# A change to a kernel

A Trainium2 kernel in raw Bass. Each change is traced through the code before it is run; then its result is given, and at the end why.

## The inputs

The reference program's inputs, by name, type and shape:

~~~text
x: float32 [8, 256, 256]
ctx_1024: float32 [8, 77, 256]
mask_Bx1xSxS2_ff1: float32 [8, 1, 256, 77]
g_xattn: float32 [1]
g_ffn: float32 [1]
L0_xattn_wq_w: float32 [256, 256]
L0_xattn_wq_b: float32 [256]
L0_xattn_wk_w: float32 [256, 256]
L0_xattn_wk_b: float32 [256]
L0_xattn_wv_w: float32 [256, 256]
L0_xattn_wv_b: float32 [256]
L0_xattn_wo_w: float32 [256, 256]
L0_xattn_wo_b: float32 [256]
L0_ffn_router_w: float32 [256, 4]
L0_ffn_router_b: float32 [4]
L0_ffn_w1: float32 [4, 256, 1024]
L0_ffn_w3: float32 [4, 256, 1024]
L0_ffn_w2: float32 [4, 1024, 256]
~~~

## The kernel

This version passes the check below. Parts that the changes do not touch are left out, as marked.

~~~python
from contextlib import ExitStack
import numpy as np
import concourse.bass as bass
from concourse import mybir
from concourse.alu_op_type import AluOpType as ALU
ACT = mybir.ActivationFunctionType
F32 = mybir.dt.float32
F32R = mybir.dt.float32r
AX = mybir.AxisListType
P = 128
B, SQ, D = 8, 256, 256
SK = 77
H, DH = 16, 16
E, F = 4, 1024
T = B * SQ
NT = T // P
QT = SQ // P
DC = D // P
HG = H // DC
GK = HG * SK
BK = 4 * SK
NC = -(-GK // P)
ROWS = [min(P, GK - c * P) for c in range(NC)]
HEAD0 = [c * P // SK for c in range(NC)]
VH = DH + 1
WIDTH = [((c * P + ROWS[c] - 1) // SK - HEAD0[c] + 1) * VH for c in range(NC)]
VC = max(WIDTH)
NS = 2 * QT
FC = F // P
TC = 512
NTC = T // TC
WN = (2 * DC * F + FC * D)
PW = 512
NPC = WN // PW
EARLY = NPC - B
MASKED = 1e9
EPS = 1e-5
def constants():
    row = np.arange(NC * P)
    ident = np.eye(P, dtype=np.float32)
    head_rows = (np.arange(P)[:, None] // DH == np.arange(HG)[None]).astype(np.float32)
    owner = np.zeros((P, NC, VC), np.float32)
    for c in range(NC):
        rows, cols = c * P + np.arange(ROWS[c])[:, None], HEAD0[c] * VH + np.arange(WIDTH[c])[None]
        owner[:ROWS[c], c, :WIDTH[c]] = rows // SK == cols // VH
    spread = (row[None] % SK == np.arange(SK)[:, None]).astype(np.float32)
    tie = (np.arange(E)[None, :] < np.arange(E)[:, None]).astype(np.float32).reshape(1, E * E)
    tie = np.repeat(tie, P, 0)
    return {"ident": ident, "head_rows": head_rows, "owner": owner.reshape(P, NC * VC), "spread": spread, "tie": tie}
def flamingo_block(nc, x, ctx_in, mask, g_xattn, g_ffn, wq, bq, wk, bk, wv, bv, wo, bo,
                   rw, rb, w1, w3, w2, ident_in, head_rows_in, owner_in, spread_in, tie_in, out):
    with ExitStack() as keep:
        def sb(name, shape, dt=F32, stack=keep):
            return stack.enter_context(nc.sbuf_tensor(name, shape, dt))
        def sem(name):
            return keep.enter_context(nc.semaphore(name))
# ... lines 57 to 68 left out
        att = ExitStack()
        maskt = sb("maskt", [P, NT, SK], stack=att)
        ctxs = stage[0:SK].rearrange("p i n -> p (i n)").rearrange("p (b d) -> p b d", b=B)
        ctxT = sb("ctxT", [P, DC, B * SK], stack=att)
        kT = sb("kT", [P, DC, B * SK], stack=att)
        vals = sb("vals", [SK, B, H * VH], stack=att)
        wqs = sb("wqs", [P, DC, D], stack=att)
        wks = sb("wks", [P, DC, D], stack=att)
# ... lines 77 to 83 left out
        ident = sb("ident", [P, P], stack=att)
        head_rows = sb("head_rows", [P, HG], stack=att)
        owner = sb("owner", [P, NC, VC], stack=att)
        spread = sb("spread", [SK, NC * P], stack=att)
        half = sb("half", [P, NT], stack=att)
        stats1 = sb("stats1", [P, NT, 6], stack=att)
# ... lines 90 to 94 left out
        mv = sb("mv", [P, QT, 2], stack=att)
        vareps = sb("vareps", [P, QT], stack=att)
        rstd = sb("rstd", [P, QT], stack=att)
        xn = sb("xn", [P, QT, D], stack=att)
        xn2 = sb("xn2", [P, QT, D], stack=att)
        xnT = sb("xnT", [P, DC, SQ], stack=att)
        xn2T = sb("xn2T", [P, DC, SQ], stack=att)
        qT = sb("qT", [P, DC, SQ], stack=att)
        kblock = sb("kblock", [P, DC, HG, SK], stack=att)
        vblock = sb("vblock", [P, NC, B, DC, VC], stack=att)
        score = sb("score", [P, NS, HG, SK], stack=att)
        zero_at = sb("zero_at", [P, HG, SK], stack=att)
        lowest = sb("lowest", [P, 2, HG], stack=att)
        prob = sb("prob", [P, 2, HG * SK], stack=att)
        probT = sb("probT", [P, 2, NC, P], stack=att)
        rden = sb("rden", [P, HG], stack=att)
        av = sb("av", [P, 2, HG, VH], stack=att)
        ctxn = sb("ctxn", [P, QT, H, DH], stack=att)
        ctxnT = sb("ctxnT", [P, DC, SQ], stack=att)
        ps_scores = [att.enter_context(nc.psum_tensor(f"ps_scores{i}", [P, 2, 512], F32)) for i in range(2)]
        ps_probT = att.enter_context(nc.psum_tensor("ps_probT", [P, 2, 512], F32))
        ps_av = att.enter_context(nc.psum_tensor("ps_av", [P, HG, VH], F32))
        ps_misc = att.enter_context(nc.psum_tensor("ps_misc", [P, 512], F32))
        ld_first = sem("ld_first")
        ld_ctx = sem("ld_ctx")
# ... lines 120 to 129 left out
        stat2_step, aggr2_step, stat2_done, rstd2_done, norm2_done = sem("stat2_step"), sem("aggr2_step"), sem("stat2_done"), sem("rstd2_done"), sem("norm2_done")
        xT_done, xT_copied = sem("xT_done"), sem("xT_copied")
        q_done, q_copied = sem("q_done"), sem("q_copied")
        kblock_done = sem("kblock_done")
        vspread_done, vblock_done = sem("vspread_done"), sem("vblock_done")
        ctxT_done, ctxT_copied = sem("ctxT_done"), sem("ctxT_copied")
        biased = sem("biased")
        scores_done, masked, soft_step, shifted, lowered = sem("scores_done"), sem("masked"), sem("soft_step"), sem("shifted"), sem("lowered")
        exp_done, turned, turned_copied = sem("exp_done"), sem("turned"), sem("turned_copied")
        av_done, rden_done, av_copied, ctx_done = sem("av_done"), sem("rden_done"), sem("av_copied"), sem("ctx_done")
# ... lines 140 to 147 left out
        def piece(e, k):
            m, q = divmod(k, 4)
            if m < 2:
                c, h = divmod(q, 2)
                return (w1, w3)[m][e:e + 1, c * P:(c + 1) * P, h * PW:(h + 1) * PW].rearrange("o p n -> p o n")
            return w2[e, 2 * q * P:2 * (q + 1) * P, :].rearrange("(c p) n -> p c n", p=P)
        def load_piece(eng, e, k, place):
            src = piece(e, k)
            eng.dma_start(stage[:, place].rearrange("p (c n) -> p c n", c=src.shape[1]), src).then_inc(staged[place], 16)
        def wide(ap, n):
            return ap.unsqueeze(1).to_broadcast([ap.shape[0], n, ap.shape[1]])
        with nc.Block() as block:
            @block.sync
            def _(sp):
# ... lines 162 to 174 left out
                sp.wait_ge(ctx_turned, DC)
                for k in range(EARLY):
                    load_piece(sp, 0, k, k)
                for b in range(B):
                    sp.wait_ge(w_lo_done[0], b + 1)
                    load_piece(sp, 0, EARLY + b, 0)
            @block.scalar
            def _(act):
# ... lines 183 to 188 left out
                for dst, src in ((bvs[:], bv), (bos[:], bo), (rbias[:], rb), (gate_in[:, 0:1], g_xattn), (gate_in[:, 1:2], g_ffn)):
                    act.dma_start(dst, src.unsqueeze(0).to_broadcast([P, src.shape[0]])).then_inc(ld_ctx, 16)
                act.dma_start(tie[:], tie_in.rearrange("p (i j) -> p i j", i=E)).then_inc(ld_ctx, 16)
                act.wait_ge(ld_ctx, LD_CTX)
                act.activation(tanh_g[:], gate_in[:], ACT.Tanh).then_inc(tanh_done, 1)
                def norm(b):
                    if isinstance(b, int) and b < 2:
                        act.wait_ge(mean_off_done, b + 1)
                    if not (isinstance(b, int) and b == 0):
                        act.wait_ge(xT_done, b)
                    for t in range(QT):
                        act.activation(xn[:, t], xall[:, bass.ds(b * QT + t, 1), :].rearrange("p o d -> p (o d)"), ACT.Identity,
                                       bias=mean_off[:, bass.ds(b * QT + t, 1)], scale=rstd1[:, bass.ds(b * QT + t, 1)]).then_inc(norm_done, 1)
                norm(0)
                for g in range(DC):
                    act.wait_ge(keys_done, g + 1)
                    act.activation(kT[:, g, :].rearrange("p (h n) -> p h n", h=2), ps_scores[g][:, :, 0:4 * SK],
                                   ACT.Identity, bias=bks[:, g:g + 1]).then_inc(keys_copied, 1)
                def xT_copy(b):
                    act.wait_ge(xT_done, b + 1)
                    act.copy(xnT[:].rearrange("p c n -> p (c n)"), ps_misc[:]).then_inc(xT_copied, 1)
                def q_copy(b):
                    act.wait_ge(q_done, b + 1)
                    act.activation(qT[:, 0, :], ps_misc[:, 0:SQ], ACT.Identity, bias=bqs[:, 0:1]).then_inc(q_copied, 1)
                    act.activation(qT[:, 1, :], ps_misc[:, SQ:], ACT.Identity, bias=bqs[:, 1:2]).then_inc(q_copied, 1)
                def exponent(b, s, first):
                    n = NS * b + s
                    act.wait_ge(lowered, n + 1)
                    if not (first and s < 2):
                        act.wait_ge(turned, n - 1)
                    act.activation(prob[:, s % 2], score[:, s].rearrange("p h k -> p (h k)"), ACT.Exp, scale=-1.0).then_inc(exp_done, 1)
                def probT_copy(b, s, first):
                    n = NS * b + s
                    act.wait_ge(turned, n + 1)
                    if not (first and s < 2):
                        act.wait_ge(av_done, n - 1)
                    act.copy(probT[:, s % 2, 0:4], ps_probT[:, 0, :].rearrange("p (c n) -> p c n", c=4)).then_inc(turned_copied, 1)
                    act.copy(probT[0:ROWS[4], s % 2, 4], ps_probT[0:ROWS[4], 1, 0:P]).then_inc(turned_copied, 1)
                def av_copy(b, s, first):
                    n = NS * b + s
                    act.wait_ge(av_done, n + 1)
                    if not (first and s < 2):
                        act.wait_ge(ctx_done, n - 1)
                    act.copy(av[:, s % 2], ps_av[:]).then_inc(av_copied, 1)
                def ctxT_copy(b):
                    act.wait_ge(ctxT_done, b + 1)
                    act.copy(ctxnT[:].rearrange("p c n -> p (c n)"), ps_misc[:]).then_inc(ctxT_copied, 1)
                def body(b, first=False, last=False):
                    if not last:
                        norm(b + 1)
                    if not first:
                        av_copy(b - 1, 2, False)
                        probT_copy(b - 1, 3, False)
                    if not last:
                        xT_copy(b + 1)
                    exponent(b, 0, first)
                    if not first:
                        av_copy(b - 1, 3, False)
                    probT_copy(b, 0, first)
                    if not first:
                        ctxT_copy(b - 1)
                    exponent(b, 1, first)
                    av_copy(b, 0, first)
                    probT_copy(b, 1, first)
                    exponent(b, 2, first)
                    if not last:
                        q_copy(b + 1)
                    av_copy(b, 1, first)
                    probT_copy(b, 2, first)
                    exponent(b, 3, first)
                    weights_hi(b + EARLY, 0, b + 2)
                def weights_hi(k, place, turn):
                    act.wait_ge(staged[place], 16 * turn)
                    act.copy(wa_hi[:, bass.ds(k * PW, PW)], stage[:, place]).then_inc(w_hi_done[place], 1)
                for k in range(EARLY):
                    weights_hi(k, k, 1)
                xT_copy(0)
                q_copy(0)
                body(0, first=True)
                with act.Fori(1, B - 1) as b:
                    body(b)
                body(B - 1, last=True)
                av_copy(B - 1, 2, False)
                probT_copy(B - 1, 3, False)
                av_copy(B - 1, 3, False)
                ctxT_copy(B - 1)
                for b in range(B):
                    act.wait_ge(x2T_done, b + 1)
                    if b:
                        act.wait_ge(xlo_done, b)
                        act.wait_ge(lg_done, b)
# ... lines 280 to 283 left out
            def _(pool):
                pool.memset(half[:], -0.5).then_inc(cleared, 1)
                pool.memset(vals[:], 1.0).then_inc(cleared, 1)
                def rsqrt(i, t0, t1):
                    pool.wait_ge(stat_done, i + 1)
                    pool.tensor_tensor(rstd1[:, t0:t1], vareps1[:, t0:t1], half[:, t0:t1], ALU.pow).then_inc(rstd_done, 1)
                def rsqrt2(b):
                    pool.wait_ge(stat2_done, b + 1)
                    if b:
                        pool.wait_ge(norm2_done, 2 * b)
                    pool.tensor_tensor(rstd[:], vareps[:], half[:, 0:QT], ALU.pow).then_inc(rstd2_done, 1)
                def keys(b, g):
                    if not (isinstance(b, int) and b == 0):
                        pool.wait_ge(scores_done, NS * (b - 1) + QT * (g + 1))
                    pool.tensor_tensor(kblock[:, g], wide(kT[:, g, bass.ds(b * SK, SK)], HG),
                                       head_rows[:].unsqueeze(2).to_broadcast([P, HG, SK]), ALU.mult).then_inc(kblock_done, 1)
                def bias_add(b):
                    pool.wait_ge(norm_done, 2 * b + 2)
                    pool.tensor_tensor(xall[:, bass.ds(b * QT, QT), :], xall[:, bass.ds(b * QT, QT), :], wide(bos[:], QT),
                                       ALU.add).then_inc(biased, 1)
                def lower(b, s):
                    pool.wait_ge(shifted, NS * b + s + 1)
                    pool.tensor_tensor(score[:, s], score[:, s], lowest[:, s % 2].unsqueeze(2).to_broadcast([P, HG, SK]),
                                       ALU.subtract).then_inc(lowered, 1)
                def body(b, first=False, last=False):
                    lower(b, 0)
                    if not last:
                        keys(b + 1, 0)
                    lower(b, 1)
                    if not last:
                        bias_add(b + 1)
                    lower(b, 2)
                    if not last:
                        keys(b + 1, 1)
                    lower(b, 3)
                    weights_lo(b + EARLY, 0, b + 2)
                def weights_lo(k, place, turn):
                    cols = bass.ds(k * PW, PW)
                    pool.wait_ge(w_hi_done[place], turn)
                    pool.tensor_tensor(wa_lo[:, cols], stage[:, place], wa_hi[:, cols].bitcast(F32), ALU.subtract).then_inc(w_lo_done[place], 1)
                pool.wait_ge(cleared, 1)
                rsqrt(0, 0, QT)
                pool.wait_ge(keys_copied, 2)
                keys(0, 0)
                keys(0, 1)
                pool.wait_ge(tanh_done, 1)
                pool.tensor_scalar(bos[:], bos[:], tanh_g[:, 0:1], 0.0, ALU.mult, ALU.add).then_inc(bo_ready, 1)
                pool.wait_ge(bo_ready, 1)
                bias_add(0)
                rsqrt(1, QT, NT)
                for k in range(EARLY):
                    weights_lo(k, k, 1)
                body(0, first=True)
                with pool.Fori(1, B - 1) as b:
                    body(b)
                body(B - 1, last=True)
                for b in range(B):
                    rsqrt2(b)
            @block.vector
            def _(dve):
                def wait_apart(signal, value):
                    dve.wait_ge(ld_first, 16 * 2)
                    dve.wait_ge(signal, value)
                def stats_of_x(t0, t1):
                    for t in range(t0, t1):
                        dve.bn_stats(stats1[:, t], xall[:, t]).then_inc(stat_step, 1)
                    dve.wait_ge(stat_step, t1)
                    for t in range(t0, t1):
                        dve.bn_aggr(mv1[:, t], stats1[:, t]).then_inc(aggr_step, 1)
                    dve.wait_ge(aggr_step, t1)
                    dve.tensor_scalar(vareps1[:, t0:t1], mv1[:, t0:t1, 1], EPS, None, ALU.add).then_inc(stat_done, 1)
                def off_mean(i, t0, t1):
                    dve.wait_ge(rstd_done, i + 1)
                    dve.scalar_tensor_tensor(out=mean_off[:, t0:t1], in0=mv1[:, t0:t1, 0], scalar=-1.0, in1=rstd1[:, t0:t1],
                                             op0=ALU.mult, op1=ALU.mult).then_inc(mean_off_done, 1)
                def residual(b):
                    dve.wait_ge(wo_done, b + 1)
                    dve.wait_ge(biased, b + 1)
                    dve.scalar_tensor_tensor(out=xall[:, bass.ds(b * QT, QT), :], in0=ps_misc[:].rearrange("p (t d) -> p t d", t=QT),
                                             scalar=tanh_g[:, 0:1], in1=xall[:, bass.ds(b * QT, QT), :],
                                             op0=ALU.mult, op1=ALU.add).then_inc(x2_done, 1)
                def stat2(b):
# ... lines 366 to 374 left out
                    if not (isinstance(b, int) and b == 0):
                        dve.wait_ge(rstd2_done, b)
                    dve.tensor_scalar(vareps[:], mv[:, :, 1], EPS, None, ALU.add).then_inc(stat2_done, 1)
                def norm2(b):
                    dve.wait_ge(rstd2_done, b + 1)
                    if not (isinstance(b, int) and b == 0):
                        dve.wait_ge(x2T_done, b)
                    for t in range(QT):
                        dve.tensor_scalar(xn2[:, t], xall[:, bass.ds(b * QT + t, 1), :].rearrange("p o d -> p (o d)"),
                                          mv[:, t, 0:1], rstd[:, t:t + 1], ALU.subtract, ALU.mult).then_inc(norm2_done, 1)
                def softmax(b, s, first, fill=()):
                    n = NS * b + s
                    t = s % QT
                    sc = score[:, s]
                    fill = list(fill)
                    def between():
                        if fill:
                            fill.pop(0)()
                    dve.wait_ge(scores_done, n + 1)
                    if not first:
                        dve.wait_ge(exp_done, n + 1 - NS)
                    mk = maskt[:, bass.ds(b * QT + t, 1), :].unsqueeze(2).to_broadcast([P, 2, 4, SK])
                    dve.tensor_tensor(sc.rearrange("p (a h) k -> p a h k", a=2), ps_scores[s % 2][:, :, 0:BK].rearrange("p a (h k) -> p a h k", h=4),
                                      mk, ALU.mult).then_inc(masked, 1)
                    between()
                    dve.wait_ge(masked, n + 1)
                    dve.tensor_scalar(zero_at[:], sc, 0.0, MASKED, ALU.is_equal, ALU.mult).then_inc(soft_step, 1)
                    between()
                    dve.wait_ge(soft_step, 2 * n + 1)
                    dve.tensor_tensor(sc, sc, zero_at[:], ALU.add).then_inc(soft_step, 1)
                    between()
                    dve.wait_ge(soft_step, 2 * n + 2)
                    dve.tensor_reduce(lowest[:, s % 2], sc, AX.X, ALU.min).then_inc(shifted, 1)
                    while fill:
                        between()
                def divide(b, s, first):
                    n = NS * b + s
                    dve.wait_ge(av_copied, n + 1)
                    if not (first and s == 0):
                        dve.wait_ge(ctx_done, n)
                    dve.reciprocal(rden[:], av[:, s % 2, :, DH]).then_inc(rden_done, 1)
                def context(b, s, first):
                    n = NS * b + s
                    g, t = s // QT, s % QT
                    dve.wait_ge(rden_done, n + 1)
                    if not first:
                        dve.wait_ge(ctxT_done, b)
                    dve.tensor_tensor(ctxn[:, t, g * HG:(g + 1) * HG, :], av[:, s % 2, :, 0:DH],
                                      rden[:].unsqueeze(2).to_broadcast([P, HG, DH]), ALU.mult).then_inc(ctx_done, 1)
                def finish(b, s, first):
                    return [lambda: divide(b, s, first), lambda: context(b, s, first)]
                def values(c, i):
                    dve.wait_ge(vspread_done, 2 * c + i + 1)
                    n = WIDTH[c]
                    half_b = slice(i * B // 2, (i + 1) * B // 2)
                    dve.tensor_tensor(vblock[0:ROWS[c], c, half_b, :, 0:n].rearrange("p b g n -> p (b g) n"),
                                      ps_scores[c % 2][0:ROWS[c], i, 0:B * n].rearrange("p (a n) -> p a n", n=n),
                                      wide(owner[0:ROWS[c], c, 0:n], B), ALU.mult).then_inc(vblock_done, 1)
                def split2(b):
                    dve.wait_ge(xhi_done, b + 1)
                    dve.tensor_tensor(xt_lo[:, :, b * SQ:(b + 1) * SQ], xn2T[:], xt_hi[:, :, b * SQ:(b + 1) * SQ].bitcast(F32),
                                      ALU.subtract).then_inc(xlo_done, 1)
                def logit(b):
                    dve.wait_ge(lg_done, b + 1)
                    dve.tensor_tensor(logits[:, bass.ds(b * QT, QT), :], ps_scores[b % 2][:, 1, 0:QT * E].rearrange("p (t e) -> p t e", t=QT),
                                      wide(rbias[:], QT), ALU.add).then_inc(lg_copied, 1)
                def body(b, first=False, last=False):
                    softmax(b, 0, first, [lambda: None, lambda: None] + ([] if first else finish(b - 1, 2, False)))
                    softmax(b, 1, first, [] if first else [lambda: None, lambda: None] + finish(b - 1, 3, False))
                    softmax(b, 2, first, [lambda: None, lambda: None] + finish(b, 0, first))
                    softmax(b, 3, first, [lambda: None, lambda: None] + finish(b, 1, first) + ([] if first else [lambda: residual(b - 1)]))
                dve.wait_ge(ld_first, 16 * 2)
                stats_of_x(0, QT)
                for c in range(DC):
                    dve.wait_ge(ctx_turned, c + 1)
                    dve.tensor_copy(ctxT[:, c, :].rearrange("p (h n) -> p h n", h=2), ps_scores[c][:, :, 0:4 * SK]).then_inc(ctx_copied, 1)
                off_mean(0, 0, QT)
                for i in range(2):
                    dve.wait_ge(vals_done, i + 1)
                    if i == 0:
                        dve.wait_ge(cleared, 2)
                    for j in range(4):
                        dve.tensor_tensor(vals[:, 4 * i + j, :].rearrange("p (h n) -> p h n", n=VH)[:, :, 0:DH],
                                          ps_scores[i][0:SK, j // 2, (j % 2) * D:(j % 2 + 1) * D].rearrange("p (h n) -> p h n", n=DH),
                                          bvs[0:SK, :].rearrange("p (h n) -> p h n", n=DH), ALU.add).then_inc(vals_copied, 1)
                for c in range(NC):
                    for i in range(2):
                        values(c, i)
                dve.wait_ge(tanh_done, 1)
                dve.wait_ge(ld_rest, 16 * 5)
                dve.tensor_scalar(maskt[:], maskt[:], -0.25, None, ALU.mult).then_inc(mask_ready, 1)
                stats_of_x(QT, NT)
                dve.wait_ge(mask_ready, 1)
                off_mean(1, QT, NT)
                body(0, first=True)
                with dve.Fori(1, B - 1) as b:
                    body(b)
                body(B - 1, last=True)
                for s in (2, 3):
                    divide(B - 1, s, False)
                    context(B - 1, s, False)
                residual(B - 1)
                for b in range(B):
                    stat2(b)
                    norm2(b)
                    if b:
                        split2(b - 1)
                        logit(b - 1)
                split2(B - 1)
                logit(B - 1)
            @block.tensor
            def _(pe):
                def turn_x(b, first):
                    pe.wait_ge(norm_done, 2 * b + 2)
                    if not (isinstance(b, int) and b == 0):
                        pe.wait_ge(q_copied, 2 * b)
                    if not first:
                        pe.wait_ge(x2_done, b - 2)
                    for c in range(DC):
                        for t in range(QT):
                            mm = pe.transpose(ps_misc[:, c * SQ + t * P:c * SQ + (t + 1) * P], xn[:, t, c * P:(c + 1) * P], ident[:])
                    mm.then_inc(xT_done, 1)
                def project_q(b, first):
                    pe.wait_ge(xT_copied, b + 1)
                    if not first:
                        pe.wait_ge(ctxT_copied, b - 1)
                    for g in range(DC):
                        for c in range(DC):
                            mm = pe.matmul(ps_misc[:, g * SQ:(g + 1) * SQ], wqs[:, c, g * P:(g + 1) * P], xnT[:, c, :],
                                           start=(c == 0), stop=(c == DC - 1))
                    mm.then_inc(q_done, 1)
                def spread_v(c, i):
                    if c >= 2:
                        pe.wait_ge(vblock_done, 2 * (c - 2) + i + 1)
                    for j in range(B // 2):
                        n = WIDTH[c]
                        mm = pe.matmul(ps_scores[c % 2][0:ROWS[c], i, j * 2 * n:(j + 1) * 2 * n].rearrange("p (g n) -> p g n", g=DC),
                                       spread[:, c * P:c * P + ROWS[c]],
                                       vals[:, i * B // 2 + j, :].rearrange("p (g n) -> p g n", g=DC)[:, :, HEAD0[c] * VH:HEAD0[c] * VH + n],
                                       start=True, stop=True)
                    mm.then_inc(vspread_done, 1)
                def scores(b, s, first):
                    g, t = s // QT, s % QT
                    if s == 0:
                        pe.wait_ge(q_copied, 2 * b + 2)
                    if t == 0:
                        pe.wait_ge(kblock_done, 2 * b + g + 1)
                    if not (first and s < 2):
                        pe.wait_ge(masked, NS * b + s - 1)
                    for h in range(2):
                        mm = pe.matmul(ps_scores[s % 2][:, h, 0:BK], qT[:, g, t * P:(t + 1) * P],
                                       kblock[:, g, 4 * h:4 * h + 4].rearrange("p h k -> p (h k)"), start=True, stop=True)
                    mm.then_inc(scores_done, 1)
                def turn_p(b, s, first):
                    pe.wait_ge(exp_done, NS * b + s + 1)
                    if not (first and s == 0):
                        pe.wait_ge(turned_copied, 2 * (NS * b + s))
                    for c in range(NC):
                        o = ps_probT[0:ROWS[c], c // 4, (c % 4) * P:(c % 4 + 1) * P]
                        mm = pe.transpose(o, prob[:, s % 2, c * P:c * P + ROWS[c]], ident[:])
                    mm.then_inc(turned, 1)
                def attend(b, s, first):
                    n, g = NS * b + s, s // QT
                    pe.wait_ge(turned_copied, 2 * (n + 1))
                    if not (first and s == 0):
                        pe.wait_ge(av_copied, n)
                    for c in range(NC):
                        w = WIDTH[c]
                        mm = pe.matmul(ps_av[:].rearrange("p h n -> p (h n)")[:, HEAD0[c] * VH:HEAD0[c] * VH + w], probT[0:ROWS[c], s % 2, c, :],
                                       vblock[0:ROWS[c], c, bass.ds(b, 1), g, 0:w].rearrange("p o n -> p (o n)"),
                                       start=(c == 0), stop=(c == NC - 1), skip_group_check=True)
                    mm.then_inc(av_done, 1)
                def turn_ctx(b, last):
                    pe.wait_ge(ctx_done, NS * (b + 1))
                    if last:
                        pe.wait_ge(x2_done, b)
                    else:
                        pe.wait_ge(xT_copied, b + 3)
                    for g in range(DC):
                        for t in range(QT):
                            mm = pe.transpose(ps_misc[:, g * SQ + t * P:g * SQ + (t + 1) * P],
                                              ctxn[:, t, g * HG:(g + 1) * HG, :].rearrange("p h n -> p (h n)"), ident[:])
                    mm.then_inc(ctxT_done, 1)
                def project_o(b, last):
                    pe.wait_ge(ctxT_copied, b + 1)
                    if not last:
                        pe.wait_ge(q_copied, 2 * (b + 3))
                    for t in range(QT):
                        for g in range(DC):
                            mm = pe.matmul(ps_misc[:, t * D:(t + 1) * D], ctxnT[:, g, t * P:(t + 1) * P], wos[:, g, :],
                                           start=(g == 0), stop=(g == DC - 1))
                    mm.then_inc(wo_done, 1)
                def body(b, first=False, last=False):
                    if not first:
                        turn_p(b - 1, 3, False)
                    scores(b, 1, first)
                    if not last:
                        turn_x(b + 1, first)
                    if not first:
                        attend(b - 1, 3, False)
                    turn_p(b, 0, first)
                    scores(b, 2, first)
                    if not first:
                        turn_ctx(b - 1, last)
                    attend(b, 0, first)
                    turn_p(b, 1, first)
                    scores(b, 3, first)
                    if not last:
                        project_q(b + 1, first)
                    attend(b, 1, first)
                    if not first:
                        project_o(b - 1, last)
                    turn_p(b, 2, first)
                    if not last:
                        scores(b + 1, 0, False)
                    attend(b, 2, first)
                pe.wait_ge(ld_first, 16 * 2)
                pe.wait_ge(ld_ctx, LD_CTX)
                for c in range(DC):
                    for b in range(B):
                        mm = pe.transpose(ps_scores[c][:, b // 4, (b % 4) * SK:(b % 4 + 1) * SK], ctxs[:, b, c * P:(c + 1) * P], ident[0:SK, 0:SK])
                    mm.then_inc(ctx_turned, 1)
                pe.wait_ge(ctx_copied, 2)
                for g in range(DC):
                    for h in range(2):
                        for c in range(DC):
                            mm = pe.matmul(ps_scores[g][:, h, 0:4 * SK], wks[:, c, g * P:(g + 1) * P], ctxT[:, c, h * 4 * SK:(h + 1) * 4 * SK],
                                           start=(c == 0), stop=(c == DC - 1))
                    mm.then_inc(keys_done, 1)
                turn_x(0, True)
                for i in range(2):
                    pe.wait_ge(keys_copied, i + 1)
                    for j in range(4):
                        for c in range(DC):
                            mm = pe.matmul(ps_scores[i][0:SK, j // 2, (j % 2) * D:(j % 2 + 1) * D], ctxT[:, c, (4 * i + j) * SK:(4 * i + j + 1) * SK],
                                           wvs[:, c, :], start=(c == 0), stop=(c == DC - 1))
                    mm.then_inc(vals_done, 1)
                pe.wait_ge(ld_rest, 16 * 5)
                project_q(0, True)
                pe.wait_ge(vals_copied, B)
                for c in range(NC):
                    for i in range(2):
                        spread_v(c, i)
                pe.wait_ge(vblock_done, 2 * NC)
                scores(0, 0, True)
                body(0, first=True)
                with pe.Fori(1, B - 1) as b:
                    body(b)
                body(B - 1, last=True)
                turn_p(B - 1, 3, False)
                attend(B - 1, 3, False)
                turn_ctx(B - 1, True)
                project_o(B - 1, True)
                for b in range(B):
                    if True:
                        pe.wait_ge(norm2_done, 2 * b + 2)
                        for c in range(DC):
                            for t in range(QT):
# ... lines 633 to 652 left out
        ps_g = ffn.enter_context(nc.psum_tensor("ps_g", [P, 2, TC], F32))
        ps_u = ffn.enter_context(nc.psum_tensor("ps_u", [P, 2, TC], F32))
        ps_y = ffn.enter_context(nc.psum_tensor("ps_y", [P, TC // P, D], F32))
# ... lines 656 to 658 left out
        TPC = TC // P
        wsets = ((wa_hi, wa_lo), (wb_hi, wb_lo))
        CF = NTC * FC
        LOADS = NTC - 1
        def w_in(e, m, part):
            return wsets[e % 2][part][:, m * DC * F:(m + 1) * DC * F].rearrange("p (c n) -> p c n", c=DC)
        def w_out(e, part):
            return wsets[e % 2][part][:, 2 * DC * F:].rearrange("p (c n) -> p c n", c=FC)
        def landed(e, j, i):
            return LOADS * e + j + (B + 1 if i == 0 else 1)
        with nc.Block() as block:
            @block.sync
            def _(sp):
                for e in range(E - 1):
                    for j in range(1, NTC):
                        for i in range(4):
                            if True:
                                sp.wait_ge(w_lo_done[i], landed(e, j, i) - 1)
                            load_piece(sp, e + 1, 4 * (j - 1) + i, i)
                for j in range(NTC):
                    sp.wait_ge(y_added, TPC * ((E - 1) * NTC + j + 1))
                    sp.dma_start(out[2 * j:2 * j + 2].rearrange("b (t p) d -> p (b t) d", p=P), xall[:, TPC * j:TPC * (j + 1), :]).then_inc(out_written, 16)
                sp.wait_ge(out_written, 16 * NTC)
            @block.scalar
            def _(act):
                act.wait_ge(rt_step, 2)
                act.activation(rt_p[:], rt_p[:], ACT.Exp).then_inc(rt_exp, 1)
                def step(e, j, f):
                    n = e * CF + j * FC + f
                    act.wait_ge(gate_done, n + 1)
                    if not (isinstance(n, int) and n < 2):
                        act.wait_ge(hid_done, n - 1)
                    act.activation(act_g[:, f % 2], ps_g[:, f % 2], ACT.Silu).then_inc(silu_done, 1)
                    act.wait_ge(hid_done, n + 1)
                    if not (isinstance(n, int) and n < 2):
                        act.wait_ge(y_step, n - 1)
                    act.copy(hid_hi[:, f % 2], hid[:]).then_inc(hid_hi_done, 1)
                def weights_hi(e, j, i):
                    act.wait_ge(staged[i], 16 * landed(e, j, i))
                    act.copy(wsets[(e + 1) % 2][0][:, bass.ds((4 * (j - 1) + i) * PW, PW)], stage[:, i]).then_inc(w_hi_done[i], 1)
                for e in range(E):
                    for f in range(FC):
                        step(e, 0, f)
                    with act.Fori(1, NTC) as j:
                        for f in range(FC):
                            step(e, j, f)
                            if e + 1 < E and f % 2:
                                weights_hi(e, j, f // 2)
            @block.vector
            def _(dve):
                steps = [0]
                def link(ins):
                    steps[0] += 1
                    ins.then_inc(rt_step, 1)
                    dve.wait_ge(rt_step, steps[0])
                def over(ap):
                    return ap.unsqueeze(2).to_broadcast([P, NT, E])
                link(dve.tensor_reduce(rt_s[:], logits[:], AX.X, ALU.max))
                link(dve.tensor_tensor(rt_p[:], logits[:], over(rt_s[:]), ALU.subtract))
                dve.wait_ge(rt_exp, 1)
                link(dve.tensor_reduce(rt_s[:], rt_p[:], AX.X, ALU.add))
                link(dve.reciprocal(rt_s[:], rt_s[:]))
                link(dve.tensor_tensor(rt_p[:], rt_p[:], over(rt_s[:]), ALU.mult))
                other = rt_p[:].unsqueeze(2).to_broadcast([P, NT, E, E])
                own = rt_p[:].unsqueeze(3).to_broadcast([P, NT, E, E])
                link(dve.tensor_tensor(rt_a[:], other, own, ALU.is_equal))
                link(dve.tensor_tensor(rt_a[:], rt_a[:], tie[:].unsqueeze(1).to_broadcast([P, NT, E, E]), ALU.mult))
                link(dve.tensor_tensor(rt_b[:], other, own, ALU.is_gt))
                link(dve.tensor_tensor(rt_a[:], rt_a[:], rt_b[:], ALU.add))
                link(dve.tensor_reduce(gates[:], rt_a[:], AX.X, ALU.add))
                link(dve.tensor_scalar(gates[:], gates[:], 2.0, None, ALU.is_lt))
                link(dve.tensor_tensor(gates[:], gates[:], rt_p[:], ALU.mult))
                link(dve.tensor_reduce(rt_s[:], gates[:], AX.X, ALU.add))
                link(dve.reciprocal(rt_s[:], rt_s[:]))
                link(dve.tensor_scalar(rt_s[:], rt_s[:], tanh_g[:, 1:2], None, ALU.mult))
                link(dve.tensor_tensor(gates[:], gates[:], over(rt_s[:]), ALU.mult))
                def step(e, j, f):
                    n = e * CF + j * FC + f
                    dve.wait_ge(silu_done, n + 1)
                    dve.wait_ge(up_done, n + 1)
                    if not (isinstance(n, int) and n < 1):
                        dve.wait_ge(hid_lo_done, n)
                    dve.tensor_tensor(hid[:], act_g[:, f % 2], ps_u[:, f % 2], ALU.mult).then_inc(hid_done, 1)
                    dve.wait_ge(hid_hi_done, n + 1)
                    dve.tensor_tensor(hid_lo[:, f % 2], hid[:], hid_hi[:, f % 2].bitcast(F32), ALU.subtract).then_inc(hid_lo_done, 1)
                def add(e, j):
                    dve.wait_ge(y_step, FC * (e * NTC + j + 1))
                    if not (e == 0 and isinstance(j, int) and j == 0):
                        dve.wait_ge(y_added, TPC * (e * NTC + j))
                    for t in range(TPC):
                        tok = xall[:, bass.ds(j * TPC + t, 1), :].rearrange("p o d -> p (o d)")
                        gate = gates[:, bass.ds(j * TPC + t, 1), e:e + 1].rearrange("p o d -> p (o d)")
                        dve.scalar_tensor_tensor(out=tok, in0=ps_y[:, t], scalar=gate, in1=tok, op0=ALU.mult, op1=ALU.add).then_inc(y_added, 1)
                def weights_lo(e, j, i):
                    hi, lo = (w[:, bass.ds((4 * (j - 1) + i) * PW, PW)] for w in wsets[(e + 1) % 2])
                    dve.wait_ge(w_hi_done[i], landed(e, j, i))
                    dve.tensor_tensor(lo, stage[:, i], hi.bitcast(F32), ALU.subtract).then_inc(w_lo_done[i], 1)
# ... lines 756 to 769 left out
            def _(pe):
# ... lines 771 to 783 left out
                def down(e, j, f):
                    n = e * CF + j * FC + f
                    pe.wait_ge(hid_lo_done, n + 1)
                    if f == 0 and not (e == 0 and isinstance(j, int) and j == 0):
                        pe.wait_ge(y_added, TPC * (e * NTC + j))
                    for t in range(TPC):
                        hh, hl = (h[:, f % 2, t * P:(t + 1) * P] for h in (hid_hi, hid_lo))
                        for i, (a, w) in enumerate(((hh, w_out(e, 0)), (hh, w_out(e, 1)), (hl, w_out(e, 0)))):
                            mm = pe.matmul(ps_y[:, t], a, w[:, f, :], start=(f == 0 and i == 0 and t % 2 == 0),
                                           stop=(f == FC - 1 and i == 2), skip_group_check=True)
                    mm.then_inc(y_step, 1)
                def wait_weights(e, k):
                    i = k % 4
                    if e:
                        pe.wait_ge(w_lo_done[i], landed(e - 1, k // 4 + 1, i))
                    else:
                        pe.wait_ge(w_lo_done[i], landed(0, 0, i))
                for e in range(E):
# ... lines 802 to 809 left out
                    with pe.Fori(1, NTC) as j:
                        for f in range(FC):
                            up(e, j, f)
                            if f:
                                down(e, j, f - 1)
                            else:
                                down(e, j - 1, FC - 1)
                down(E - 1, NTC - 1, FC - 1)
        ffn.close()
LD_CTX = 16 * 14
_CONST = ["ident", "head_rows", "owner", "spread", "tie"]
_INS = ["x", "ctx_1024", "mask_Bx1xSxS2_ff1", "g_xattn", "g_ffn", "L0_xattn_wq_w", "L0_xattn_wq_b", "L0_xattn_wk_w",
        "L0_xattn_wk_b", "L0_xattn_wv_w", "L0_xattn_wv_b", "L0_xattn_wo_w", "L0_xattn_wo_b", "L0_ffn_router_w",
        "L0_ffn_router_b", "L0_ffn_w1", "L0_ffn_w3", "L0_ffn_w2"]
def kernel(**inputs):
# ... lines 825 to 828 left out
    for name, a in [(n, inputs[n]) for n in _INS] + list(constants().items()):
        a = np.ascontiguousarray(a)
        arrays[f"in_{name}"] = a
        args.append(nc.dram_tensor(f"in_{name}", a.shape, mybir.dt.from_np(a.dtype), kind="ExternalInput").ap())
    result = nc.dram_tensor("out_x", (B, SQ, D), F32, kind="ExternalOutput").ap()
# ... lines 834 to 837 left out
~~~

## The check

Each version is built for the chip and then run in the instruction-level simulator with its race detector on. The run must end, and the outputs must be finite and agree with the reference within bounds. A version can fail by a data race, a semaphore race, a deadlock, NaN or inf, wrong values, a read of memory that it has not written, or a refusal by the build. The simulator fills memory that was never written with NaN and refuses most reads of bytes that still belong to an earlier tile.

## Change 1, to the kernel above

~~~diff
--- before.py
+++ after.py
@@ -241,22 +241,23 @@
                         probT_copy(b - 1, 3, False)
                     if not last:
                         xT_copy(b + 1)
-                    exponent(b, 0, first)
+                    exponent(b, 1, first)
                     if not first:
                         av_copy(b - 1, 3, False)
                     probT_copy(b, 0, first)
+                    if not last:
+                        q_copy(b + 1)
+                    exponent(b, 2, first)
                     if not first:
                         ctxT_copy(b - 1)
-                    exponent(b, 1, first)
                     av_copy(b, 0, first)
                     probT_copy(b, 1, first)
-                    exponent(b, 2, first)
-                    if not last:
-                        q_copy(b + 1)
+                    exponent(b, 3, first)
+                    weights_hi(b + EARLY, 0, b + 2)
                     av_copy(b, 1, first)
                     probT_copy(b, 2, first)
-                    exponent(b, 3, first)
-                    weights_hi(b + EARLY, 0, b + 2)
+                    if not last:
+                        exponent(b + 1, 0, False)
                 def weights_hi(k, place, turn):
                     act.wait_ge(staged[place], 16 * turn)
                     act.copy(wa_hi[:, bass.ds(k * PW, PW)], stage[:, place]).then_inc(w_hi_done[place], 1)
@@ -264,6 +265,7 @@
                     weights_hi(k, k, 1)
                 xT_copy(0)
                 q_copy(0)
+                exponent(0, 0, True)
                 body(0, first=True)
                 with act.Fori(1, B - 1) as b:
                     body(b)
@@ -310,12 +312,12 @@
                     if not last:
                         keys(b + 1, 0)
                     lower(b, 1)
+                    lower(b, 2)
                     if not last:
                         bias_add(b + 1)
-                    lower(b, 2)
+                    lower(b, 3)
                     if not last:
                         keys(b + 1, 1)
-                    lower(b, 3)
                     weights_lo(b + EARLY, 0, b + 2)
                 def weights_lo(k, place, turn):
                     cols = bass.ds(k * PW, PW)
@@ -439,10 +441,9 @@
                     dve.tensor_tensor(logits[:, bass.ds(b * QT, QT), :], ps_scores[b % 2][:, 1, 0:QT * E].rearrange("p (t e) -> p t e", t=QT),
                                       wide(rbias[:], QT), ALU.add).then_inc(lg_copied, 1)
                 def body(b, first=False, last=False):
-                    softmax(b, 0, first, [lambda: None, lambda: None] + ([] if first else finish(b - 1, 2, False)))
-                    softmax(b, 1, first, [] if first else [lambda: None, lambda: None] + finish(b - 1, 3, False))
-                    softmax(b, 2, first, [lambda: None, lambda: None] + finish(b, 0, first))
-                    softmax(b, 3, first, [lambda: None, lambda: None] + finish(b, 1, first) + ([] if first else [lambda: residual(b - 1)]))
+                    for s in range(NS - 1):
+                        softmax(b, s, first, [] if first else [lambda: None, lambda: None] + finish(b - 1, s + 1, False))
+                    softmax(b, 3, first, [lambda: None, lambda: None] + finish(b, 0, first) + ([] if first else [lambda: residual(b - 1)]))
                 dve.wait_ge(ld_first, 16 * 2)
                 stats_of_x(0, QT)
                 for c in range(DC):
@@ -470,7 +471,7 @@
                 with dve.Fori(1, B - 1) as b:
                     body(b)
                 body(B - 1, last=True)
-                for s in (2, 3):
+                for s in (1, 2, 3):
                     divide(B - 1, s, False)
                     context(B - 1, s, False)
                 residual(B - 1)
@@ -496,8 +497,6 @@
                     mm.then_inc(xT_done, 1)
                 def project_q(b, first):
                     pe.wait_ge(xT_copied, b + 1)
-                    if not first:
-                        pe.wait_ge(ctxT_copied, b - 1)
                     for g in range(DC):
                         for c in range(DC):
                             mm = pe.matmul(ps_misc[:, g * SQ:(g + 1) * SQ], wqs[:, c, g * P:(g + 1) * P], xnT[:, c, :],
@@ -549,7 +548,7 @@
                     if last:
                         pe.wait_ge(x2_done, b)
                     else:
-                        pe.wait_ge(xT_copied, b + 3)
+                        pe.wait_ge(q_copied, 2 * (b + 3))
                     for g in range(DC):
                         for t in range(QT):
                             mm = pe.transpose(ps_misc[:, g * SQ + t * P:g * SQ + (t + 1) * P],
@@ -557,8 +556,6 @@
                     mm.then_inc(ctxT_done, 1)
                 def project_o(b, last):
                     pe.wait_ge(ctxT_copied, b + 1)
-                    if not last:
-                        pe.wait_ge(q_copied, 2 * (b + 3))
                     for t in range(QT):
                         for g in range(DC):
                             mm = pe.matmul(ps_misc[:, t * D:(t + 1) * D], ctxnT[:, g, t * P:(t + 1) * P], wos[:, g, :],
@@ -567,26 +564,27 @@
                 def body(b, first=False, last=False):
                     if not first:
                         turn_p(b - 1, 3, False)
-                    scores(b, 1, first)
+                    scores(b, 2, first)
                     if not last:
                         turn_x(b + 1, first)
                     if not first:
                         attend(b - 1, 3, False)
                     turn_p(b, 0, first)
-                    scores(b, 2, first)
+                    scores(b, 3, first)
+                    if not last:
+                        project_q(b + 1, first)
+                    attend(b, 0, first)
                     if not first:
                         turn_ctx(b - 1, last)
-                    attend(b, 0, first)
                     turn_p(b, 1, first)
-                    scores(b, 3, first)
-                    if not last:
-                        project_q(b + 1, first)
+                    if not last:
+                        scores(b + 1, 0, False)
                     attend(b, 1, first)
                     if not first:
                         project_o(b - 1, last)
                     turn_p(b, 2, first)
                     if not last:
-                        scores(b + 1, 0, False)
+                        scores(b + 1, 1, False)
                     attend(b, 2, first)
                 pe.wait_ge(ld_first, 16 * 2)
                 pe.wait_ge(ld_ctx, LD_CTX)
@@ -617,6 +615,7 @@
                         spread_v(c, i)
                 pe.wait_ge(vblock_done, 2 * NC)
                 scores(0, 0, True)
+                scores(0, 1, True)
                 body(0, first=True)
                 with pe.Fori(1, B - 1) as b:
                     body(b)
~~~

### Trace

1. The hunks, in order (NS=4, QT=2, B=8, EARLY=4; n = 4b+s).
- ACT `body`: `exponent` runs one step earlier, as (b,1), (b,2), (b,3), (b+1,0); `q_copy` moves before `ctxT_copy`; `weights_hi` moves up. Touches `prob`, `score`, `qT`, `ps_misc`, `stage`.
- ACT prologue: adds `exponent(0, 0, True)`.
- Pool `body`: `lower(b,2)` moves before `bias_add`, `lower(b,3)` before `keys(b+1,1)`. Touches `score`, `lowest`, `kblock`.
- DVE `body`: `finish` lags three steps instead of two; with `first`, s=0,1,2 get the fill `[]`. Touches `av`, `rden`, `ctxn`, `lowest`.
- DVE tail: s in (1,2,3).
- `project_q` loses `ctxT_copied`; `turn_ctx` waits `q_copied` 2(b+3); `project_o` loses `q_copied`. All on `ps_misc`.
- PE `body`: scores run as (b,2), (b,3), (b+1,0), (b+1,1); `project_q` precedes `turn_ctx`.
- PE prologue: adds `scores(0, 1, True)`, `ps_scores[1]`.

2. Counts. Scores are issued (0,0), (0,1), then (0,2), (0,3), (1,0), (1,1), and so on; the last body issues (7,2), (7,3), for 32 in n order. Exponents: (0,0), then (0,1) to (1,0), last body (7,1) to (7,3), again 32. Contexts: (0,0) in body 0; (b-1,1), (b-1,2), (b-1,3), (b,0) in body b; tail (7,1) to (7,3). `scores_done`, `exp_done` and `ctx_done` still equal n+1 after step n. No new operand or shape appears.

3. Is `ps_misc` (one bank) still handed on safely without the two waits? PE order in body b: `turn_x(b+1)`, `project_q(b+1)`, `turn_ctx(b-1)`, `project_o(b-1)`.
- b=1: `turn_x(2)` waits `q_copied` 4, the end of `q_copy(1)`.
- `project_q(2)` waits `xT_copied` 3.
- `turn_ctx(0)` waits `q_copied` 2·3=6, which `q_copy(2)` reaches.
- `project_o(0)` waits `ctxT_copied` 1.
- b=2: `turn_x(3)` waits `x2_done` 1, `residual(0)`.
- b=7: `turn_ctx(6, last)` waits `x2_done` 6, `residual(5)`, the reader of `project_o(5)`; `turn_ctx(7)` waits 7.

With `turn_ctx(b-1)` now behind `project_q(b+1)`, the last `ctxT_copy` before `project_q(b+1)` is that of b-2, which `project_o(b-2)`, earlier in the queue, has waited for. Each writer waits for the previous reader.

4. `qT` and `kblock`. `q_copy(b+1)` overwrites `qT` after `q_done` b+2, and `project_q(b+1)` follows `scores(b, 3)` on PE. The Trainium skill, TensorE: Matmul & The Clock Gate, states that matmuls start and end in program order, so the last reader is finished. `keys(b+1, g)` waits `scores_done` 4b+2(g+1): 2 and 4 for b=0, the last readers of each half. `scores(1,0)` waits `kblock_done` 3 and `scores(1,2)` waits 4. Both buffers hold.

5. `ps_scores`, `prob`, `av`.
- `scores(0,1,True)` follows `pe.wait_ge(vblock_done, 2 * NC)`, so `ps_scores[1]` is free. `scores(0,2)` waits `masked` 1, the reader of `ps_scores[0]`.
- `exponent(0,1,first)` is the first writer of `prob[:,1]`. `exponent(1,0)` waits `turned` 3, `turn_p(0,2)`, the reader of slot 0.
- `av_copy` n waits `ctx_done` n-1, the context of step n-2, same slot.

These waits depend on n only, and step 2 keeps n aligned.

6. A cycle of waits? Trip b=1.
- DVE `softmax(1,0)`: `divide(0,1)` needs `av_copy(0,1)`, which ACT issues before `exponent(1,0)`.
- `softmax(1,1)`: needs `av_copy(0,2)`, behind `attend(0,2)`, behind `scores(1,1)` (`masked` 4, met in `softmax(0,3)`).
- `softmax(1,2)`: needs `av_copy(0,3)`, which waits `ctx_done` 2, given in `softmax(1,0)`.
- PE `turn_ctx(0)`: `ctx_done` 4 comes at the end of `softmax(1,2)`; `q_copy(2)` precedes `exponent(1,2)`.
- `softmax(1,3)`: `divide(1,0)` needs `av_copy(1,0)`, behind `ctxT_copy(0)`, available as above.
- `residual(0)` needs `project_o(0)`, behind `scores(2,0)` (`masked` 7, `kblock_done` 5) and `attend(1,1)`; neither needs `x2_done`.
- `weights_hi` turn 3 needs `w_lo_done[0]` 2 through SP, given at the end of Pool body 0.
- Prologue: `exponent(0,0)` needs `lowered` 1, hence `scores(0,0)` and the four early `weights_hi`, already issued. `norm(1)` follows and releases `turn_x(1)`.

The last trip drops calls and has `turn_ctx(6, last)` wait `x2_done` 6 in place of `q_copied`, which `residual(5)` gives in the trip before. Every wait can be met.

7. `lowest` has two slots. DVE writes `dve.tensor_reduce(lowest[:, s % 2], sc, AX.X, ALU.min)`; Pool reads `lowest[:, s % 2]` in `lower` after `shifted`. DVE never waits on `lowered`. What keeps the reduce of step n behind `lower` of step n-2? `between()` runs three times before the reduce, so the third fill entry, `divide`, and its `av_copied` wait stand in front of it. ACT meets each `exponent` wait on `lowered` before issuing later copies.
- `softmax(1,0)` needs `lowered` 3: `av_copy(0,1)` follows `exponent(0,3)`, which waited for 4.
- `softmax(1,1)` needs 4: `av_copy(0,2)` follows `exponent(1,0)`, 5.
- `softmax(1,2)` needs 5: `av_copy(0,3)` follows `exponent(1,1)`, 6.
- `softmax(b,3)` needs 4b+2: `av_copy(b,0)` follows `exponent(b,2)`, 4b+3. This includes b=0.

Trips 1 to 7 and step (0,3) are ordered.

8. Step (0,2) remains. Before the change it carried `finish(b, 0, first)`, whose `av_copied` 1 lay behind `exponent(0,0)` and so behind `lower(0,0)`. Now `[] if first` empties the fill, and `exp_done` is skipped under `first`. Its reduce writes `lowest[:, 0]`, the bytes `lower(0,0)` reads. The waits on DVE up to that point are `scores_done` 1, 2, 3 and its own `masked` and `soft_step`.
- `scores_done` 3 comes from `scores(0,2)`, now the first PE call of body 0, ahead of `turn_x(1)` and `turn_p(0,0)`.
- It waits `kblock_done` 2 and `masked` 1. `keys(0,1)` is issued on Pool before `lower(0,0)`, so it says nothing about that read; `masked` is DVE's own.
- Earlier PE waits (`q_copied` 2, `vblock_done` 10) precede `exponent(0,0)` or come from DVE.

No chain leads from `lowered` 1 to this reduce. The Trainium skill, Trainium Architecture — The Big Picture, states that engines synchronize only through semaphores. Pool's read and DVE's overwrite of `lowest[:, 0]` are unordered on every schedule. Pool also has four `weights_lo` calls in front of `lower(0,0)`, so a late read is possible.

9. The rest. `bias_add(b+1)` keeps `norm_done` 2b+4, and `residual` keeps `biased`. `context` keeps `ctxT_done` b before writing `ctxn`; `divide` keeps `ctx_done` n before writing `rden`. `stat2` and `kernel` are partly left out and untouched by the diff.

10. Weighing. The counts, the `ps_misc` chain and the wait graph close. One fault stands: the write-after-read on `lowest[:, 0]` between `lower(0, 0)` on Pool and the reduce of `softmax(0, 2)` on DVE, in the first trip, with no semaphore path on any schedule. Wrong values would follow only if Pool is late, and they rank below it. The forecast is that the race detector stops the run with a data race there.

Verdict before the run: it fails with a data race (chance of passing: 7 in 100).

### Result

The version failed with a data race.

~~~text
RaceCondition: Single-core race (core 0)
WRITE(lowest) without proper synchronization with prior op READ(lowest) which is Pool instruction #18, but this WRITE is only synchronized with Pool instructions through #13.
Prior Instruction I-412 :  PL TensorTensor wait:S[shifted]>=1 out=[dt.float32@score_set:[[2464, 128], [1, 616]]] in=[dt.float32@score_set:[[2464, 128], [1, 616]], dt.float32@lowest_set:[[16, 128], [1, 8], [0, 77]]] op=AluOpType.subtract  update:S[lowered]++1
Current Instruction I-636 : DVE TensorReduce wait:S[soft_step]>=6 out=[dt.float32@lowest_set:[[16, 128], [1, 8]]] in=[dt.float32@score_set+1232:[[2464, 128], [77, 8], [1, 77]]] op=AluOpType.min axis=AxisListType.X  update:S[shifted]++1
~~~

## Trying a fix

Step 8 found this fault. Pool #18, I-412, is `lower(0, 0)`; I-636 is the reduce of `softmax(0, 2)`, as `score_set+1232` and `soft_step` 6 show, and DVE knows Pool only through #13. A wait for `lowered` 1 must precede that write of `lowest`.

~~~diff
--- before.py
+++ after.py
@@ -406,4 +406,6 @@
                     dve.tensor_tensor(sc, sc, zero_at[:], ALU.add).then_inc(soft_step, 1)
                     between()
+                    if first and s >= 2:
+                        dve.wait_ge(lowered, n - 1)
                     dve.wait_ge(soft_step, 2 * n + 2)
                     dve.tensor_reduce(lowest[:, s % 2], sc, AX.X, ALU.min).then_inc(shifted, 1)
~~~

In the first body the reduce of step 2 now waits for `lowered` 1 and that of step 3 for 2, the Pool reads of the same slot. Later bodies keep the order through `av_copied`. `lower(0, 0)` needs only `shifted` 1 and earlier Pool work, none of it dependent on step 2, so no cycle arises. The remaining risk is a second fault that this race hid, since the run stopped inside body 0; the counts and buffer hand-overs recount cleanly. Chance of passing: 88 in 100.

The patched version passed the check.

The run confirms the wait for `lowered` 1 in the simulator; the patched version was not run on a chip. The patch cures the fault and keeps the new order, giving up only the freedom of that reduce to start before `lower(0, 0)`, and the Pool work ahead of it, has ended. The wait for `lowered` 2 in step 3 repeats an order already given by `divide(0, 0)`, so it was not shown to be needed. A wait for `exp_done` 1 at the same place would also do.

## Why change 1 failed

The rule comes from the Trainium skill, Trainium Architecture — The Big Picture: engines synchronize only through semaphores.

Before the change, `scores(0, 2)` followed `turn_p(0, 0)`, which waits `exp_done` 1, and the fill `finish(b, 0, first)` waited `av_copied` 1. Both lie behind `exponent(0, 0)` and its wait.

The pair is unordered on a chip too (not run): a write landing during the read can give one head two shifts, while a wholly late read largely cancels in the division by `rden`.

The trace in hindsight. Step 8 decided it, and the message names its pair. It names one former guard, `av_copied` 1; the second was `turn_p(0,0)` with `exp_done` 1 ahead of `scores(0,2)`. Its list of DVE waits covers body 0 and omits the prologue's `rstd_done` 2, likely the last link to Pool in the message, which precedes the read. The patched version keeps the new order and passed, which supports steps 2 to 6 in the simulator. It also keeps the two slots of `lowest`, so the pass bears on step 7's chains for trips 1 to 7; that of step (0,3) now has a direct wait beside it and was not tested alone. No second fault showed.

To carry over. When a software pipeline is reordered, take each reused buffer whose writer has no direct wait on its reader and rebuild the indirect semaphore chain for every step. Include the first trip, where `first` drops waits and fills.
